# A change to a kernel

A Trainium2 kernel in raw Bass. Each change is traced through the code before it is run; then its result is given, and at the end why.

## The inputs

The reference program's inputs, by name, type and shape:

~~~text
L0_attn_x: float32 [8, 256, 128]
L0_attn_Wq: float32 [1024, 128]
L0_attn_Wk: float32 [1024, 128]
L0_attn_Wv: float32 [2048, 128]
L0_attn_Wb: float32 [16, 128]
L0_attn_Wa: float32 [16, 128]
L0_attn_A_log: float32 [16]
L0_attn_dt_bias: float32 [16]
L0_attn_Wo: float32 [128, 2048]
L0_attn_conv_q: float32 [1024, 4]
L0_attn_conv_k: float32 [1024, 4]
L0_attn_conv_v: float32 [2048, 4]
L0_ffn_weight: float32 [128, 128]
L1_attn_wq: float32 [128, 128]
L1_attn_wk: float32 [32, 128]
L1_attn_wv: float32 [32, 128]
L1_attn_wo: float32 [128, 128]
L1_ffn_Wr: float32 [8, 128]
L1_ffn_Wg: float32 [8, 512, 128]
L1_ffn_Wu: float32 [8, 512, 128]
L1_ffn_Wd: float32 [8, 128, 512]
~~~

## The kernel

This version passes the check below. Parts that the changes do not touch are left out, as marked.

~~~python
import concourse.bass as bass
from concourse import mybir
from contextlib import ExitStack
F32 = mybir.dt.float32
BF16 = mybir.dt.bfloat16
ALU = mybir.AluOpType
ACT = mybir.ActivationFunctionType
AX = mybir.AxisListType
NB, T, D = 8, 256, 128
H, DK, DV = 16, 64, 128
NE, DFF = 8, 512
NP = NB // 2
# ... lines 13 to 16 left out
NN = NP * NG
RK = 10
LAG = 9
NTL = (4 * 128 * 2 + 127 * NE) // 128
NWT = 4
# ... lines 22 to 24 left out
def program(nc, x_d, wqkv_d, conv_d, wab_d, gate_d, wo_d, sgn_d, awq_d, awk_d, awv_d, awo_d,
            wr_d, wall_d, acst_d, ident_d, bmask_d, emask_d, lmask_d, sel_d, reset_d, tri_d, amask_d, disp_d, out_d):
    with ExitStack() as ctx:
# ... lines 28 to 51 left out
        CS = SM[:, 5632:5888].rearrange("p (q k h) -> p q k h", q=NP, k=4)
        gate = SM[0:80, 6400:6405]
        EX = SM[:, 0:3072].rearrange("p (i t) -> p i t", i=6)
        ahead = nc.dram_tensor("ahead", (NP, H, 2, 2, 256), F32, kind="Internal").ap()
# ... lines 56 to 84 left out
        WT = [KQf[:, 1536 * i:1536 * i + 1536] for i in range(NWT)]
# ... lines 86 to 96 left out
        XS = WQ[:, 0:128 * NTL].rearrange("p (k d) -> p k d", d=128)
        XE = WQ[:, 2048:2048 + 128 * NTL]
# ... lines 99 to 105 left out
        EK = WQ[:, 5344:5344 + NTL]
        T84 = WQ[:, 5360:5392].rearrange("p (e k) -> p e k", e=8)
        T88 = WQ[:, 5392:5456].rearrange("p (a b) -> p a b", a=8)
        TK8 = WQ[:, 5456:5456 + 8 * NTL].rearrange("p (k e) -> p k e", e=8)
# ... lines 110 to 112 left out
        xs = nc.dram_tensor("xs", (128 * NTL, 128), F32, kind="Internal").ap()
        ys = nc.dram_tensor("ys", (128 * NTL, 128), F32, kind="Internal").ap()
        AMf = flat(AMt[:, :, :, :, :])
        HB = [AMf[:, 4096 + i * 512:4608 + i * 512] for i in range(4)]
        YS = AMf[:, 6144:6144 + 128 * NTL].rearrange("p (k d) -> p k d", d=128)
# ... lines 118 to 136 left out
        CB = sb("CB", [128, 4, 8])
# ... lines 138 to 163 left out
        s_rp, s_rd, s_re, s_ps = (sem(f"s_{n}") for n in ("rp", "rd", "re", "ps"))
        s_z, s_sc, s_xl, s_xp, s_xc, s_yc, s_yd, s_yg = (sem(f"s_{n}") for n in ("z", "sc", "xl", "xp", "xc", "yc", "yd", "yg"))
        s_wt = [sem(f"s_wt{i}") for i in range(NWT)]
        s_g, s_u, s_rg, s_h, s_dn, s_xe = (sem(f"s_{n}") for n in ("g", "u", "rg", "h", "dn", "xe"))
        def ct_of(t):
            return (1 - t % 2) * 8 + (t // 2) % 8
        def squares_of(t):
            return (et, vc)[t // 2 % 2][:, t % 2, :] if t < NK0 else kc[:, t % 2, :]
        def ky_of(t):
            return (ky, vy)[t // 2 % 2 if t < NK0 else 0][:, t % 2]
        def kc_of(t):
            return (kc, qb)[t // 2 % 2 if t < NK0 else 0][:, t % 2, :]
        def kbank(t):
            return bank[t % 2 if t < NK0 else 3 - t % 2]
        def vbank(v):
            return bank[2 * (v % 2)]
        def obank(n, hh):
            return bank[1 if hh and n < NN - 3 else 6]
        def wbank(n, hh):
            return bank[1 if hh and n < NN - 3 else 4]
        def gbank(q):
            return bank[(3, 2, 1)[q % 3]]
        def wide(b):
            return b[:, :].rearrange("p (j n) -> p j n", j=NJ)
        def mask(lv, q):
            return lmask[q, lv:lv + 1, :].to_broadcast([q.stop - q.start, NJ, 64])
        def N4(n):
            return AMt[:, n % 3].rearrange("p h b (c n) -> p (h b) c n", c=3)
        def OT(n):
            return Vt[:, n % 4].rearrange("p h t n -> p h (t n)")
        ALL = slice(0, 128)
        NORMS = [(a, p, 4 * p, 4, xT[:, p % 3, :]) for a, p in
                 (("l0", 0), ("l0", 1), ("l0", 2), ("sg", 0), ("l0", 3), ("sg", 1), ("sg", 2))]
        NORMS += [("at", 0, 0, 4, xT[:, 2, :]), ("sg", 3, 12, 4, xT[:, 0, :]), ("at", 1, 4, 4, xT[:, 2, :])]
        for p in range(NP):
            NORMS.append(("ex", p, 4 * p, 4, xT[:, (p + 1) % 2, :]))
            if p + 2 < NP:
                NORMS.append(("at", p + 2, 4 * p + 8, 4, xT[:, 2, :]))
        NI = {(a, i): k for k, (a, i, _, _, _) in enumerate(NORMS)}
        GAP = {}
        for p in range(NP):
            if p:
                GAP[NG * p + 2] = ("gates", p)
            if 1 <= p < NP - 1:
                GAP[NG * p + 7] = ("norm", ("l0", p + 1))
            if p < NP - 1:
                GAP[NG * p + 21] = ("norm", ("sg", p))
                GAP[NG * p + 22] = ("signed", p)
        for p in range(1, NP):
            GAP[NG * (p + 1)] = ("sources", p)
        GAP[NN + LAG - 1] = ("norm", ("at", 0))
        assert len(GAP) == 4 * NP - 1
        def gap(s, kind):
            k, v = GAP[s] if s in GAP else (None, None)
            return v if k == kind else None
        GROUPS = [(g, c) for g in range(4) for c in range(2)]
        BSTEPS = [(0, g, 0) for g in range(4)] + [(1, g, m0) for g in range(4) for m0 in (0, 2)]
        STEPS = [("norm", 0), ("kv", 0)] + [("q", r) for r in range(4)] + [("max", k) for k in range(12)]
        STEPS += [("turn", k) for k in range(4)] + [("exp", a) for a in range(6)] + [("sum", 0), ("exp", 6), ("pv", 0)]
        STEPS += [("exp", a) for a in range(7, 12)] + [("sum", 1), ("pv", 1), ("fin", 0)]
        DSTEPS = [(0, g, 0) for g in range(4)] + [(1, g, t) for g in range(4) for t in range(2)]
        SH, NA = 8, 40
# ... lines 226 to 234 stand in the diff
        NORM_AT = {NA * q + 33: ("at", q + 1) for q in range(NP - 1)}
        MORE = {NN + LAG: (0, 8), NN + LAG + 1: (8, 10), NN + LAG + 2: (18, 8)}
        DRAIN = 26
        def step(it, ch):
            q, i = (it - SH * ch) // NA, (it - SH * ch) % NA
            return (q,) + STEPS[i] if 0 <= q < NP and i < len(STEPS) else (0, "none", 0)
        USE5 = []
        for it in range(NIT):
            if it in NORM_EX:
                USE5.append(NORM_EX[it])
            if behind(it, R1) is not None:
                USE5.append(("router", behind(it, R1)))
            if behind(it, R3) is not None:
                USE5.append(("places", behind(it, R3)))
            for ch in range(2):
                q, kind, k = step(it, ch)
                if kind in ("kv", "sum", "fin"):
                    USE5.append((kind, 2 * q + ch, k))
            if it in NORM_AT:
                USE5.append(NORM_AT[it])
        def bank5(j):
            return bank[5] if j > 1 else bank[3]
        def bankP(q, ch):
            return bank[6 + ch] if q or ch else bank[2]
        def read5(use):
            if use[0] in ("at", "ex"):
                return s_nxT, NI[use] + 1
            if use[0] == "router":
                return s_rd, ND * use[1] + 1
            if use[0] == "places":
                return s_rd, ND * use[1] + 24
            return s_b5, len([u for u in USE5[:USE5.index(use) + 1] if u[0] in ("kv", "sum", "fin")])
        def free5(use):
            i = USE5.index(use)
            return read5(USE5[i - 1]) if i else (s_am, 6 * NN)
        NS_SET = 9
        ND = 32
        NSU = 29
        NK0 = 2 * LAG + 2
        block = ctx.enter_context(nc.Block())
        @block.sync
        def _(e):
            e.dma_start(X[:, :, :], x_d.rearrange("b (c p) d -> p (b c) d", p=128)).then_inc(l_x, 16)
            e.dma_start(ident[:, :], ident_d).then_inc(l_id, 16)
            e.dma_start(conv[:, :, :], conv_d).then_inc(l_cv, 16)
            e.dma_start(wqkv, wqkv_d).then_inc(l_wq, 16)
            e.dma_start(wab[:, :], wab_d).then_inc(l_wab, 16)
            e.dma_start(gate[:, 0:3], gate_d).then_inc(l_gate, 16)
            e.dma_start(sel[:, :], sel_d).then_inc(l_sel, 16)
            e.dma_start(emask[:, :], emask_d).then_inc(l_msk, 16)
            e.dma_start(bmask[:, :], bmask_d).then_inc(l_msk, 16)
            e.dma_start(lmask[:, :, :], lmask_d[:, 4:6, :]).then_inc(l_msk, 16)
            e.dma_start(reset, reset_d).then_inc(l_rs, 16)
            e.dma_start(wo, wo_d).then_inc(l_wo, 16)
            e.dma_start(acst[:, :], acst_d).then_inc(l_as, 16)
            e.dma_start(sgn[:, :], sgn_d).then_inc(l_as, 16)
            def lengths(p):
                e.wait_ge(s_gs, p + 1)
                for k in range(2):
                    e.dma_start(ahead[p, :, :, k, :], gn[32 * k + 32:32 * k + 48, :].rearrange("h (b t) -> h b t", b=2)).then_inc(s_row, 16)
                e.wait_ge(s_row, 32 * p + 32)
            def spread(n, i):
# ... lines 297 to 316 left out
            def weights():
                e.wait_ge(s_gk, 3 * (NN - 2))
                for dst, src in ((flat(awq), awq_d), (flat(awk), awk_d), (awv, awv_d), (wr, wr_d), (flat(tri), tri_d), (amask, amask_d),
                                 (flat(awo), awo_d)):
                    e.dma_start(dst, src).then_inc(l_aw, 16)
# ... lines 322 to 325 left out
            for k in range(0, NTL, 2):
                m = min(2, NTL - k)
                e.dma_start(xs.rearrange("(p r) d -> p r d", p=128)[:, k:k + m, :],
                            idle[:, 0:256 * m].bitcast(F32).rearrange("p (r d) -> p r d", d=128)).then_inc(s_z, 16)
            for n in range(NN):
# ... lines 331 to 335 left out
                if n == NN - 3: weights()
            e.wait_ge(s_gk, 3 * NN)
            e.dma_start(disp, disp_d).then_inc(l_dp, 16)
            def rows_in(p):
                e.wait_ge(s_sc, 128 * p + 128)
                e.wait_ge(s_xp, 4 * p)
                for b in range(4):
                    w = min(4, NTL - 4 * b)
                    e.dma_start(XS[:, 4 * b:4 * b + w, :],
                                xs[512 * b:512 * b + 128 * w, :].rearrange("(k s) d -> s k d", s=128)).then_inc(s_xl, 16)
            def result(p, k):
                e.wait_ge(s_yc, NTL * p + k + 1)
# ... lines 348 to 355 left out
            for p in range(NP):
                rows_in(p)
                for k in range(NTL):
                    result(p, k)
                    if p and k == 3: put(p - 1)
            put(NP - 1)
            e.wait_ge(s_out, 16 * NT)
        @block.tensor
        def _(e):
# ... lines 365 to 375 left out
            def gap_wait(s):
                p = gap(s, "gates")
                if p is not None:
                    e.wait_ge(s_gd, 7 * p + 2)
                key = gap(s, "norm")
                if key is not None:
                    e.wait_ge(s_nxT, NI[key] + 1)
                p = gap(s, "signed")
                if p is not None:
                    e.wait_ge(s_sgx, p + 1)
                p = gap(s, "sources")
                if p is not None:
# ... lines 388 to 619 left out
            def att(ch, it):
# ... lines 621 to 624 left out
                if kind == "kv":
                    if q:
                        e.wait_ge(s_dc[ch], 2 * q)
                    elif ch:
                        e.wait_ge(s_gn, NP)
# ... lines 630 to 725 left out
            def places(p):
                if p == 0:
                    e.wait_ge(l_dp, 16)
                e.wait_ge(s_rd, ND * p + 11)
                e.wait_ge(*free5(("places", p)))
                e.matmul(bank[5][:, 0:32], ahead_of, SEL[:, :, :].rearrange("p t e -> p (t e)"), start=True, stop=False, skip_group_check=True)
                for t in range(3):
                    e.matmul(bank[5][:, 8 * t + 8:32].rearrange("p (t e) -> p t e", e=8), all_ones,
                             SEL[:, t:t + 1, :].to_broadcast([128, 3 - t, 8]), start=False, stop=t == 2, skip_group_check=True)
                for t in range(4):
                    ins = e.matmul(bank[5][:, 32:40], all_ones, SEL[:, t, :], start=t == 0, stop=t == 3, skip_group_check=True)
                ins.then_inc(s_ps, 1)
            def turn(p):
                e.wait_ge(s_xl, 64 * p + 64)
                if p:
                    e.wait_ge(s_rg, NTL * p)
                    e.wait_ge(s_h, NTL * p)
                else:
                    e.wait_ge(s_vV, 2 * NN)
                    e.wait_ge(s_dc[0], 2)
                    e.wait_ge(*read5(("fin", 1, 0)))
                for b in range(4):
                    for k in range(4 * b, min(4 * b + 4, NTL)):
                        ins = e.transpose(bank[b][:, (k % 4) * 128:(k % 4) * 128 + 128], XS[:, k, :], ident[:, :])
                    ins.then_inc(s_xp, 1)
            def gate_mm(p, k):
                f = NTL * p + k
                if k == 0:
                    e.wait_ge(s_xc, 4 * p + 4)
                e.wait_ge(s_wt[f % NWT], 16 * (f // NWT) + 16)
                if f >= 2:
                    e.wait_ge(s_rg, f - 1)
                for jj in range(4):
                    ins = e.matmul(bank[f % 2][:, jj * 128:jj * 128 + 128], WT[f % NWT][:, jj * 128:jj * 128 + 128],
                                   XE[:, 128 * k:128 * k + 128], start=True, stop=True)
                ins.then_inc(s_g, 1)
            def up_mm(p, k):
                f = NTL * p + k
                if f >= 2:
                    e.wait_ge(s_h, f - 1)
                for jj in range(4):
                    ins = e.matmul(bank[2 + f % 2][:, jj * 128:jj * 128 + 128], WT[f % NWT][:, 512 + jj * 128:640 + jj * 128],
                                   XE[:, 128 * k:128 * k + 128], start=True, stop=True)
                ins.then_inc(s_u, 1)
            def down_mm(p, k, part):
                f = NTL * p + k
                if part[0] == 0:
                    if f:
                        e.wait_ge(s_yc, f)
                    else:
                        e.wait_ge(s_sgx, NP)
                    e.wait_ge(s_h, f + 1)
                for jj in part:
                    ins = e.matmul(bank[4][:, (f % 4) * 128:(f % 4) * 128 + 128], HB[f % 4][:, jj * 128:jj * 128 + 128],
                                   WT[f % NWT][:, 1024 + jj * 128:1152 + jj * 128], start=jj == 0, stop=jj == 3)
                if part[-1] == 3:
                    ins.then_inc(s_dn, 1)
            def expert(p, n):
                k = n // 2
                if n == 2 * NTL:
                    down_mm(p, NTL - 1, range(4))
                elif n % 2 == 0:
                    gate_mm(p, k)
                    if k: down_mm(p, k - 1, range(2))
# ... lines 790 to 795 stand in the diff
                if behind(it, R1) is not None:
                    router(behind(it, R1))
                if behind(it, R3) is not None:
                    places(behind(it, R3))
# ... lines 800 to 811 stand in the diff
            def more(s, k):
                first, n = MORE[s] if s in MORE else (0, 0)
                if k < n:
                    iteration(first + k)
            for s in range(LAG, NN + LAG + 3):
                g, i, j, w = s - LAG, s - LAG - 1, s - LAG - 2, s - LAG - 3
                has_k, has_g, has_i, has_j, has_w = LAG < s < NN, 0 <= g < NN, 0 <= i < NN, 0 <= j < NN, w >= 0
                has_p = LAG <= s < NN - 1
                if has_g: gram(g, 0)
                if g == NN: vtr(2 * g - 1)
                more(s, 0)
                if has_j: inv_a(j, 1)
                elif j < 0: fill(2)
                more(s, 1)
                if has_w: squares(w)
                more(s, 2)
                if has_g: gram(g, 1)
                if gap(s, "gates") is not None: gates(s // NG)
                if gap(s, "norm") is not None: norm(gap(s, "norm"), bank[0], s_vV, 2 * g - 1)
                if gap(s, "signed") is not None: signed_mm(gap(s, "signed"), bank[0], s_vV, 2 * g - 1)
                if gap(s, "sources") is not None: sources(gap(s, "sources"))
                if has_j: inv_b(j, 1)
                elif j < 0: fill(4)
                more(s, 3)
                if has_g: gram(g, 2)
                if 0 < g < NN: vtr(2 * g - 1)
                if has_j: inv_c(j)
                elif j < 0: fill(2)
                more(s, 4)
                if has_g: vproj(2 * g)
                if has_j: inv_d(j)
                elif j < 0: fill(2)
                if has_g: vproj(2 * g + 1)
                if has_k and s % NG == NG - 1: ksel(2 * s)
                if has_k and s % NG == NG - 1: ksel(2 * s + 1)
                if has_w: wout(w, 0)
                elif w < 0: fill(2)
                if has_j: solve1(j)
                elif j < 0: fill(2)
                more(s, 5)
                if has_k and s % NG < NG - 1: ksel(2 * s)
                if has_k and s % NG < NG - 1: ksel(2 * s + 1)
                if has_w: wout(w, 1)
                elif w < 0: fill(2)
                if has_p: kproj(2 * s + 2)
                if has_j: solve2(j)
                elif j < 0: fill(2)
                more(s, 6)
                if has_i: inv_a(i, 0)
                if has_p: kproj(2 * s + 3)
                elif has_g: fill(4)
                if has_j: solve3(j)
                elif j < 0: fill(2)
                more(s, 7)
                if has_i: inv_b(i, 0)
                if has_j: out(j, 0)
                elif j < 0: fill(2)
                more(s, 8)
                if has_g: vtr(2 * g)
                if has_j: out(j, 1)
                more(s, 9)
            for it in range(DRAIN, NIT):
                iteration(it)
                if it == DRAIN + 1:
                    norm(("sg", NP - 1), bank[5], s_yfo, NN)
                if it == DRAIN + 3:
                    signed_mm(NP - 1, bank[4], s_x, 8 * NN)
        @block.scalar
        def _(e):
# ... lines 881 to 1046 left out
            def relu(p, k):
                f = NTL * p + k
# ... lines 1049 to 1052 left out
            def ycopy(p, k):
                f = NTL * p + k
                e.wait_ge(s_dn, f + 1)
                if p:
                    e.wait_ge(s_yd, 16 * NTL * p)
                e.activation(YS[:, k, :], bank[4][:, (f % 4) * 128:(f % 4) * 128 + 128], ACT.Copy).then_inc(s_yc, 1)
            def expert(p, n):
                k = n // 2
                if n == 2 * NTL:
                    ycopy(p, NTL - 1)
# ... lines 1063 to 1070 left out
            def iteration(it):
                if it in NORM_EX:
                    norm(NORM_EX[it])
                if behind(it, R5) is not None:
                    turn(behind(it, R5))
                att(0, it)
                if it in ITEMS:
                    expert(*ITEMS[it])
                if behind(it, 2) is not None:
                    e.wait_ge(s_rd, ND * behind(it, 2) + 3)
# ... lines 1081 to 1088 left out
            for s in range(LAG, NN + LAG + 3):
# ... lines 1090 to 1099 left out
                if gap(s, "norm") is not None: norm(gap(s, "norm"))
                if gap(s, "sources") is not None: sources(gap(s, "sources"))
# ... lines 1102 to 1110 left out
                if gap(s, "gates") is not None: gates1(s // NG)
# ... lines 1112 to 1119 left out
                if gap(s, "gates") is not None: gates2(s // NG)
# ... lines 1121 to 1135 left out
            for it in range(DRAIN, NIT):
                iteration(it)
                if it == DRAIN + 1:
                    norm(("sg", NP - 1))
        @block.vector
        def _(e):
# ... lines 1142 to 1164 left out
            def norm2(key):
# ... lines 1166 to 1174 left out
                if key == ("ex", NP - 1):
                    e.wait_ge(s_sc, 128 * (NP - 1))
# ... lines 1177 to 1366 left out
                mx3 = MXf[ch].rearrange("p (y g) -> p y g", g=2)
                e.wait_ge(s_bx[ch], 12 * q + 12)
                e.tensor_scalar(MXf[ch], MXf[ch], -1.0, None, ALU.mult).then_inc(s_tp[ch], 1)
                e.wait_ge(s_tp[ch], 2 * q + 1)
                e.tensor_copy(to(0), mx3).then_inc(s_cm[ch], 1)
                e.wait_ge(s_cm[ch], 3 * q + 1)
                e.tensor_tensor(mx3, mx3, to(0), ALU.subtract).then_inc(s_tp[ch], 1)
                e.wait_ge(s_tp[ch], 2 * q + 2)
                e.tensor_copy(to(1), mx3).then_inc(s_cm[ch], 1)
                e.wait_ge(s_cm[ch], 3 * q + 2)
                e.tensor_tensor(to(2), mx3, to(1), ALU.subtract).then_inc(s_cm[ch], 1)
            def att(ch, it):
                q, kind, k = step(it, ch)
                j = 2 * q + ch
                b, b5 = bankP(q, ch), bank5(j)
                if kind == "kv":
                    if q == 0 and ch == 0:
                        e.wait_ge(s_one, 2)
                        e.wait_ge(s_vtr, 2 * NN)
                    e.wait_ge(s_ak[ch], q + 1)
                    if q:
                        e.wait_ge(s_a1[ch], 5 * q - 4)
                    e.tensor_tensor(kb[ch], b[:, :], acst[:, 4:5].to_broadcast([128, 512]), ALU.add).then_inc(s_akb[ch], 1)
                    e.wait_ge(s_akv[ch], q + 1)
                    e.tensor_copy(VZ[ch][:, :, :, 0:8], b5[:, 0:64].rearrange("p (c g d) -> p c g d", c=2, g=4)).then_inc(s_b5, 1)
                    split1(q, ch, 0)
                elif kind == "q":
                    split1(q, ch, k + 1)
                    split2(q, ch, k)
                elif kind == "max":
                    if k == 0:
                        split2(q, ch, 4)
                    c, g, m0 = BSTEPS[k]
                    per = 4 // (c + 1)
                    e.wait_ge(s_bm[ch], 12 * q + k + 1)
                    e.tensor_reduce(MX[ch][:, c, g // 2, m0:m0 + per, g % 2], b[:, :].rearrange("p (m t) -> p m t", m=per),
                                    AX.X, ALU.max).then_inc(s_bx[ch], 1)
                    if k == 11:
                        top(q, ch)
                elif kind == "turn":
                    e.wait_ge(s_ct[ch], 4 * q + k + 1)
                    q3 = QT[ch][:, k // 2, 2 * (k % 2):2 * (k % 2) + 2, :].rearrange("p m t -> p (m t)")
                    e.tensor_tensor(q3, q3, b[:, :], ALU.add).then_inc(s_cq[ch], 1)
                elif kind == "sum":
                    e.wait_ge(s_sm[ch], 2 * q + k + 1)
                    e.reciprocal(RC[ch], b5[:, :]).then_inc(s_b5, 1)
                elif kind == "pv":
                    e.wait_ge(*read5(("sum", j, k)))
                    e.wait_ge(s_dv[ch], 2 * q + k + 1)
                    if q:
                        e.wait_ge(s_eo[ch], q)
                    e.tensor_tensor(CT[ch][:, k, :], b[:, :], RC[ch], ALU.mult).then_inc(s_dc[ch], 1)
                elif kind == "fin":
                    e.wait_ge(s_eo[ch], q + 1)
                    e.tensor_tensor(X[:, 2 * j:2 * j + 2, :], X[:, 2 * j:2 * j + 2, :], b5[:, 0:256].rearrange("p (t n) -> p t n", t=2),
                                    ALU.add).then_inc(s_b5, 1)
            def router(p):
                a = ND * p
                if p == 0:
                    e.wait_ge(l_aw, 112)
                e.wait_ge(s_rp, p + 1)
                e.tensor_copy(LG[:, :, :], bank[5][:, 0:32].rearrange("p (t e) -> p t e", t=4)).then_inc(s_rd, 1)
                e.wait_ge(s_rd, a + 1)
# ... lines 1430 to 1436 stand in the diff
                e.tensor_reduce(S1[:, :], SC[:, :, :], AX.X, ALU.add).then_inc(s_rd, 1)
                e.wait_ge(s_rd, a + 4)
                e.reciprocal(S1[:, :], S1[:, :]).then_inc(s_rd, 1)
                e.wait_ge(s_rd, a + 5)
                e.tensor_tensor(SC[:, :, :], SC[:, :, :], S1[:, :].unsqueeze(2).to_broadcast([128, 4, 8]), ALU.mult).then_inc(s_rd, 1)
                e.wait_ge(s_rd, a + 6)
                other = SC[:, :, :].unsqueeze(2).to_broadcast([128, 4, 8, 8])
# ... lines 1444 to 1454 stand in the diff
                e.tensor_reduce(C, CMP, AX.X, ALU.add).then_inc(s_rd, 1)
                e.wait_ge(s_rd, a + 10)
# ... lines 1457 to 1462 stand in the diff
                e.tensor_reduce(S1[:, :], C, AX.X, ALU.add).then_inc(s_rd, 1)
                e.wait_ge(s_rd, a + 13)
                e.tensor_scalar(S1[:, :], S1[:, :], 1.1920928955078125e-07, None, ALU.add).then_inc(s_rd, 1)
                e.wait_ge(s_rd, a + 14)
                e.reciprocal(S1[:, :], S1[:, :]).then_inc(s_rd, 1)
                e.wait_ge(s_rd, a + 15)
                e.tensor_tensor(C, C, S1[:, :].unsqueeze(2).to_broadcast([128, 4, 8]), ALU.mult).then_inc(s_rd, 1)
                e.wait_ge(s_rd, a + 16)
                e.tensor_tensor(M01, R01, C.unsqueeze(1).to_broadcast([128, 2, 4, 8]), ALU.mult).then_inc(s_rd, 1)
                e.wait_ge(s_rd, a + 17)
                e.tensor_reduce(WAB[:, p % 2], M01, AX.X, ALU.add).then_inc(s_rd, 1)
            def places(p):
                a = ND * p
                pos = bank[5][:, 0:32].rearrange("p (t e) -> p t e", t=4)
                e.wait_ge(s_ps, p + 1)
                e.tensor_tensor(T84, bank[5][:, 32:40].unsqueeze(2).to_broadcast([128, 8, 4]),
                                kv128.unsqueeze(1).to_broadcast([128, 8, 4]), ALU.is_gt).then_inc(s_rd, 1)
                e.wait_ge(s_rd, a + 19)
                e.tensor_reduce(TL, T84, AX.X, ALU.add).then_inc(s_rd, 1)
                e.wait_ge(s_rd, a + 20)
                e.tensor_tensor(T88, TL.unsqueeze(1).to_broadcast([128, 8, 8]), tri[:, 0], ALU.mult).then_inc(s_rd, 1)
                e.wait_ge(s_rd, a + 21)
                e.tensor_reduce(ST8, T88, AX.X, ALU.add).then_inc(s_rd, 1)
# ... lines 1486 to 1491 stand in the diff
                e.tensor_reduce(SF, M01, AX.X, ALU.add).then_inc(s_rd, 1)
                e.wait_ge(s_rd, a + 26)
                e.tensor_copy(SLOT[:, p % 2], SF).then_inc(s_rd, 1)
                e.tensor_tensor(TK8, EN.unsqueeze(1).to_broadcast([128, NTL, 8]),
                                kvs[:, 0:NTL].unsqueeze(2).to_broadcast([128, NTL, 8]), ALU.is_le).then_inc(s_rd, 1)
                e.wait_ge(s_rd, a + 28)
                e.tensor_reduce(EK, TK8, AX.X, ALU.add).then_inc(s_rd, 1)
                e.wait_ge(s_rd, a + 29)
                e.tensor_scalar(EK, EK, NE - 1.0, 128.0, ALU.min, ALU.mult).then_inc(s_rd, 1)
                e.wait_ge(s_rd, a + 30)
                e.tensor_scalar(EK, EK, pidx, None, ALU.add).then_inc(s_rd, 1)
                e.wait_ge(s_rd, a + 31)
                e.tensor_copy(ROW[:, p % 2, 0:NTL], EK).then_inc(s_rd, 1)
            def turn(p):
                for b in range(2, 4):
                    w = 128 * min(4, NTL - 4 * b)
                    e.wait_ge(s_xp, 4 * p + b + 1)
                    e.tensor_copy(XE[:, 512 * b:512 * b + w], bank[b][:, 0:w]).then_inc(s_xc, 1)
            def hidden(p, k):
                f = NTL * p + k
                e.wait_ge(s_rg, f + 1)
                e.wait_ge(s_u, f + 1)
                if f >= 4:
                    e.wait_ge(s_dn, f - 3)
                e.tensor_tensor(HB[f % 4], bank[2 + f % 2][:, :], RG[f % 4], ALU.mult).then_inc(s_h, 1)
            def total(p):
                e.wait_ge(s_yg, 128 * p + 128)
                for a in range(2):
                    for k in range(4):
                        if a:
                            e.wait_ge(s_xe, 8 * p + k + 1)
                        t = 4 * p + k
                        e.scalar_tensor_tensor(X[:, t, :], YG[:, a, k, :], WAB[:, p % 2, a, k:k + 1], X[:, t, :],
                                               ALU.mult, ALU.add).then_inc(s_xe, 1)
            def iteration(it):
                if it + 3 in NORM_EX:
                    p = NORM_EX[it + 3][1]
                    for ch in range(2):
                        e.wait_ge(*read5(("fin", 2 * p + ch, 0)))
                    norm(("ex", p))
                if it + 1 in NORM_EX:
                    norm2(NORM_EX[it + 1])
                if it + 5 in NORM_AT:
                    norm(NORM_AT[it + 5])
                if it + 2 in NORM_AT:
                    norm2(NORM_AT[it + 2])
                att(0, it)
# ... lines 1539 to 1547 stand in the diff
                    hidden(ITEMS[it][0], ITEMS[it][1] // 2)
                att(1, it)
                if behind(it, R6) is not None:
                    total(behind(it, R6))
            def more(s, k):
                first, n = MORE[s] if s in MORE else (0, 0)
                if k < n:
                    iteration(first + k)
            e.wait_ge(l_as, 32)
            STEP_AT = {3: (0,), 4: (1,), 5: (2,), 6: (3,), 7: (4,)}
            for s in range(LAG, NN + LAG + 3):
                g, i, j, w = s - LAG, s - LAG - 1, s - LAG - 2, s - LAG - 3
                has_k, has_g, has_i, has_j, has_w = LAG < s < NN, 0 <= g < NN, 0 <= i < NN, 0 <= j < NN, w >= 0
                has_p = LAG <= s < NN - 1
                has_l, p = s % NG == 0 and LAG < s <= NN, s // NG - 1
                has_e = s % NG == NG - 1 and LAG < s < NN
                has_n = s % NG == NG - 1 and s + 1 < NN
                if has_l: lengths2(p)
                if has_k: kconv(2 * s, [0, 1])
                if has_g: am(g, 0)
                if has_g: am(g, 1)
                more(s, 0)
                if has_j: inv_p(j, 1)
                if has_k: kconv(2 * s, [2])
                more(s, 1)
                if 0 < g < NN: vfin(2 * g - 1)
                if has_g: am(g, 2)
                if has_g: am(g, 3)
                if has_w and not has_g: rms(w)
                more(s, 2)
                if gap(s, "gates") is not None: gates1(s // NG)
                if has_j: inv_y(j, 1)
                if gap(s, "signed") is not None: signed(gap(s, "signed"), bank[0])
                if has_k: kconv(2 * s + 1, [0])
                if has_w and has_g: rms(w)
                if has_k: kconv(2 * s + 1, [1])
                more(s, 3)
                if has_k: kconv(2 * s + 1, [2])
                if has_g: am(g, 4)
                if has_k: kfin(2 * s)
                if has_g: am(g, 5)
                if has_k: kfin(2 * s + 1)
                more(s, 4)
                if has_i: inv_t(i)
                if gap(s + 1, "norm") is not None: norm2(gap(s + 1, "norm"))
                if has_i: inv_0(i)
                if has_w: wout(w, 0)
                if has_e: lengths1(s // NG)
                more(s, 5)
                if has_g: vconv(2 * g)
                if has_j and has_g and not has_p: solve2(j)
                if has_w: wout(w, 1)
                if has_j and not (has_g and not has_p): solve2(j)
                more(s, 6)
                if has_i: inv_p(i, 0)
                more(s, 7)
                if LAG < s < NN and s % NG in STEP_AT:
                    for k in STEP_AT[s % NG]: gates2(s // NG, k)
                if gap(s + 2, "norm") is not None: norm(gap(s + 2, "norm"))
                if has_g: vfin(2 * g)
                if has_g: vconv(2 * g + 1)
                if has_i: inv_y(i, 0)
                more(s, 8)
                if g == NN - 1: vfin(2 * g + 1)
                more(s, 9)
            norm(("sg", NP - 1))
            for it in range(DRAIN, NIT):
                iteration(it)
                if it == DRAIN:
                    norm2(("sg", NP - 1))
                if it == DRAIN + 3:
                    signed(NP - 1, bank[4])
        @block.gpsimd
        def _(e):
# ... lines 1622 to 1648 left out
                    e.wait_ge(s_su, c)
                    e.tensor_tensor(sub[:, :, 0:k, k + 1:16], sub[:, :, 0:k, k + 1:16], tmp[:, :, 0:k, 0:15 - k],
                                    ALU.subtract).then_inc(s_su, 1)
            def masks(n):
                em = emask[:, :].rearrange("p (k t) -> p k t", k=2)
                for i in range(6):
                    e.wait_ge(s_ring[i // 4], (64 if i < 4 else 32) * (n + 1))
                    if i < 4:
                        x = EX[:, i, :].rearrange("p (k t) -> p k t", k=2)[:, :, 0:128]
                        e.tensor_tensor(x, x, em, ALU.add).then_inc(s_mk, 1)
                    else:
                        x = EX[:, i, :].rearrange("p (b k t) -> p b k t", b=2, k=2)
                        e.tensor_tensor(x, x, em.unsqueeze(1).to_broadcast([128, 2, 2, 128]), ALU.add).then_inc(s_mk, 1)
            norm(("l0", 1))
            masks(0)
            for s in range(LAG, NN + LAG + 3):
                g, w = s - LAG, s - LAG - 3
                if gap(s + 1, "norm") is not None:
                    norm(gap(s + 1, "norm"))
                if w >= 0:
                    e.wait_ge(s_r1, w + 1)
                    if w:
                        e.wait_ge(s_x, 8 * w)
                    e.tensor_tensor(RR[:, 1, :, :], RR[:, 0, :, :], nh[:, :].rearrange("p (t h) -> p t h", t=4), ALU.pow).then_inc(s_r2, 1)
                if g == NN - 1:
                    e.wait_ge(s_exp, 6 * NN)
                    e.memset(SM[:, 0:2048], 0.0).then_inc(s_one, 1)
                    e.memset(SM[:, 4608:5120], 0.0).then_inc(s_one, 1)
                if g + 1 < NN: masks(g + 1)
                if g < NN: substitute(g)
            e.wait_ge(s_r2, NN)
            def scatter(p):
                e.wait_ge(s_rd, ND * p + 27)
                e.wait_ge(s_z, 16 * ((NTL + 1) // 2))
                e.wait_ge(s_xl, 64 * p)
                for t in range(4):
                    for a in range(2):
                        e.indirect_dma_start(out=xs, out_offset=bass.IndirectOffsetOnAxis(ap=SLOT[:, p % 2, a, t:t + 1], axis=0),
                                             in_=xn[:, t, :], in_offset=None).then_inc(s_sc, 16)
            def weights(p, tiles):
                e.wait_ge(s_rd, ND * p + 32)
                for k in tiles:
                    f = NTL * p + k
                    if f >= NWT:
                        e.wait_ge(s_dn, f - NWT + 1)
                    else:
                        e.wait_ge(s_gk, 3 * NN)
                    e.indirect_dma_start(out=WT[f % NWT], out_offset=None, in_=wall_d,
                                         in_offset=bass.IndirectOffsetOnAxis(ap=ROW[:, p % 2, k:k + 1], axis=0)).then_inc(s_wt[f % NWT], 16)
            def back(p):
                e.wait_ge(s_yd, 16 * NTL * (p + 1))
                if p:
                    e.wait_ge(s_xe, 8 * p)
                for a in range(2):
                    for t in range(4):
                        e.indirect_dma_start(out=YG[:, a, t, :], out_offset=None, in_=ys,
                                             in_offset=bass.IndirectOffsetOnAxis(ap=SLOT[:, p % 2, a, t:t + 1], axis=0)).then_inc(s_yg, 16)
            for key in (("sg", NP - 1), ("at", 1)):
                norm(key)
            norm(("ex", 0))
            for p in range(NP):
                scatter(p)
# ... lines 1711 to 1719 stand in the diff
    import concourse.bacc as _bacc
    from concourse import mybir as _mybir
    from concourse.bass_utils import run_bass_kernel_spmd as _run
    i = {k: np.asarray(v) for k, v in inputs.items()}
    c = np.ascontiguousarray
    f4 = np.float32
    r = np.arange(128)
    arrays = {
        "x": i["L0_attn_x"],
        "wqkv": np.concatenate([i["L0_attn_Wq"].T, i["L0_attn_Wk"].T, i["L0_attn_Wv"].T], axis=1),
        "conv": np.concatenate([i["L0_attn_conv_q"], i["L0_attn_conv_k"], i["L0_attn_conv_v"]]).reshape(32, 128, 4).transpose(1, 0, 2),
        "wo": i["L0_attn_Wo"].T.reshape(16, 128, 128).transpose(1, 0, 2),
        "sgn": i["L0_ffn_weight"].T,
        "awq": i["L1_attn_wq"].T.reshape(128, 2, 2, 4, 8).transpose(0, 1, 3, 2, 4).reshape(128, 128),
        "awk": i["L1_attn_wk"].T,
        "awv": i["L1_attn_wv"].T,
        "wr": i["L1_ffn_Wr"].T,
        "wall": np.concatenate([i["L1_ffn_Wg"].transpose(0, 2, 1), i["L1_ffn_Wu"].transpose(0, 2, 1),
                                i["L1_ffn_Wd"].transpose(0, 2, 1).reshape(8, 4, 128, 128).transpose(0, 2, 1, 3).reshape(8, 128, 512)],
                               axis=2).reshape(1024, 1536),
    }
    s, t = r[:, None], r[None, :]
    lm = np.zeros((128, 6, 64), f4)
    for lv in range(6):
        m = 1 << lv
        a, b = (s % 64) // m, t[:, :64] // m
        lm[:, lv, :] = (a % 2 == 1) & (b == a - 1)
    lm[:, 0, :] = (s % 2 == 0) & (t[:, :64] == s % 64 + 1)
    sel = (np.arange(30)[None, :] - 14 == s // 64).astype(f4)
    wab = np.zeros((128, 96), f4)
    gate = np.zeros((80, 3), f4)
    for o, sign in ((0, 1), (32, -1), (64, -1)):
        wab[:, o:o + 16] = i["L0_attn_Wa"].T
        gate[o:o + 16] = np.stack([i["L0_attn_A_log"], i["L0_attn_dt_bias"], np.full(16, sign, f4)], axis=1)
    wab[:, 80:96] = i["L0_attn_Wb"].T
    reset = np.ones((80, 512), f4)
    reset[:, ::256] = 0
    e = np.arange(8)
    tri = np.stack([e[None, :] < e[:, None], e[None, :] > e[:, None]]).astype(f4)
    part = np.array([[0, 0, 1, 0, 2, 1], [0, 1, 0, 2, 0, 1]])
    acst = np.zeros((128, 5), f4)
    for k in range(96):
        row = 64 * (k // 48) + k % 48
        for side in range(2):
            j = part[side, k % 48 // 8]
            acst[row, 2 * side:2 * side + 2] = [-1.0 * (j >= 1), -1.0 * (j >= 2)]
    acst[[48, 49, 50, 112, 113, 114], 4] = 1
    arrays |= {
        "acst": acst,
        "ident": np.eye(128, dtype=f4),
        "bmask": -(s % 64 // 16 == t[:, :64] // 16).astype(f4),
        "emask": np.concatenate([np.where(t <= s, f4(-1e30), f4(0)), np.where(t < s, f4(-1e30), f4(0))], axis=1),
        "lmask": lm,
        "sel": sel,
        "wab": wab,
        "gate": gate,
        "reset": reset,
        "disp": np.concatenate([s < t, np.ones((128, 128)), np.broadcast_to(np.arange(16), (128, 16)), s,
                                np.broadcast_to(128 * np.arange(4), (128, 4))], axis=1).astype(f4),
        "tri": np.broadcast_to(tri, (128, 2, 8, 8)).reshape(128, 128),
    }
    for k in ("awq", "awk"):
# ... lines 1782 to 1799 left out
~~~

## The check

Each version is built for the chip and then run in the instruction-level simulator with its race detector on. The run must end, and the outputs must be finite and agree with the reference within bounds. A version can fail by a data race, a semaphore race, a deadlock, NaN or inf, wrong values, a read of memory that it has not written, or a refusal by the build. The simulator fills memory that was never written with NaN and refuses most reads of bytes that still belong to an earlier tile. The race detector takes semaphore waits and drains, with what follows from them, as order. Queue order serves between TensorE's matmuls and transposes, except in the row-tile case below; on another engine it does not order a compute instruction's write after an earlier compute instruction's read, whatever the distance. It also counts as data races, when nothing orders them, two engines on one PSUM bank and 32-partition quadrant, reads included; two matmuls from different row tiles of one tiling mode into one bank and quadrant; and two Pool instructions in which different Q7 cores both read or both write the same 16 partitions, the cores being counted from each operand's start partition. A wait on an engine's compute instruction covers its earlier compute instructions. Most reads of SBUF or PSUM bytes last written under another tensor's name are refused, padding included.

## Change 1, to the kernel above

~~~diff
--- before.py
+++ after.py
@@ -226,9 +226,9 @@
         ITEMS = {}
         for p in range(NP):
             for k in range(2 * NTL + 1):
-                ITEMS[NA * (p + 1) + 37 + k] = (p, k)
+                ITEMS[NA * (p + 1) + 39 + k] = (p, k)
         NORM_EX = {NA * (p + 1) + 10: ("ex", p) for p in range(NP)}
-        R1, R2, R3, R4, R5, R6 = 1, 3, 6, 7, 26, 68
+        R1, R2, R3, R4, R5, R6 = 1, 3, 7, 9, 28, 70
         NIT = NA * NP + 10 + R6 + 1
         def behind(it, k):
             return NORM_EX[it - k][1] if it - k in NORM_EX else None
@@ -790,6 +790,8 @@
                 else:
                     up_mm(p, k)
                     if k: down_mm(p, k - 1, range(2, 4))
+            def idle_at(it):
+                return NA + 39 < it < NA * NP + 8 and it not in ITEMS and behind(it, R5) is None
             def iteration(it):
                 if it in NORM_EX:
                     norm(NORM_EX[it], bank[5], *free5(NORM_EX[it]))
@@ -800,12 +802,12 @@
                 if behind(it, R5) is not None:
                     turn(behind(it, R5))
                 att(0, it)
-                if 0 < it < NA + 13:
+                if 0 < it < NA + 38 or idle_at(it):
                     warm()
                 if it in ITEMS:
                     expert(*ITEMS[it])
                 att(1, it)
-                if DRAIN <= it < NA + 13:
+                if DRAIN <= it < NA + 38:
                     warm()
                 if it in NORM_AT:
                     norm(NORM_AT[it], bank[5], *free5(NORM_AT[it]))
@@ -1430,7 +1432,7 @@
                 e.tensor_reduce(S1[:, :], LG[:, :, :], AX.X, ALU.max).then_inc(s_rd, 1)
                 e.wait_ge(s_rd, a + 2)
                 e.tensor_tensor(LG[:, :, :], LG[:, :, :], S1[:, :].unsqueeze(2).to_broadcast([128, 4, 8]), ALU.subtract).then_inc(s_rd, 1)
-            def router2(p):
+            def shares(p):
                 a = ND * p
                 C = CB[:, :, :]
                 e.wait_ge(s_re, p + 1)
@@ -1444,11 +1446,15 @@
                 own = SC[:, :, :].unsqueeze(3).to_broadcast([128, 4, 8, 8])
                 e.tensor_tensor(CMP, other, own, ALU.is_ge)
                 e.tensor_tensor(CM2, other, own, ALU.is_gt).then_inc(s_rd, 1)
+            def ranks(p):
+                a = ND * p
                 e.wait_ge(s_rd, a + 7)
                 for t in range(4):
                     e.tensor_tensor(CMP[:, t], CMP[:, t], tri[:, 0], ALU.mult)
                     ins = e.tensor_tensor(CM2[:, t], CM2[:, t], tri[:, 1], ALU.mult)
                 ins.then_inc(s_rd, 1)
+            def best(p):
+                a, C = ND * p, CB[:, :, :]
                 e.wait_ge(s_rd, a + 8)
                 e.tensor_tensor(CMP, CMP, CM2, ALU.add).then_inc(s_rd, 1)
                 e.wait_ge(s_rd, a + 9)
@@ -1457,6 +1463,8 @@
                 e.tensor_scalar(R01[:, 0], C, 0.0, None, ALU.is_equal)
                 e.tensor_scalar(R01[:, 1], C, 1.0, None, ALU.is_equal)
                 e.tensor_scalar(SEL, C, 1.5, None, ALU.is_lt).then_inc(s_rd, 1)
+            def mixture(p):
+                a, C = ND * p, CB[:, :, :]
                 e.wait_ge(s_rd, a + 11)
                 e.tensor_tensor(C, SEL, SC[:, :, :], ALU.mult).then_inc(s_rd, 1)
                 e.wait_ge(s_rd, a + 12)
@@ -1486,6 +1494,8 @@
                 e.wait_ge(s_rd, a + 22)
                 e.tensor_tensor(EN, ST8, TL, ALU.add).then_inc(s_rd, 1)
                 e.scalar_tensor_tensor(SL, ST8.unsqueeze(1).to_broadcast([128, 4, 8]), 128.0, pos, ALU.mult, ALU.add).then_inc(s_rd, 1)
+            def rows(p):
+                a = ND * p
                 e.wait_ge(s_rd, a + 24)
                 e.tensor_tensor(M01, R01, SL.unsqueeze(1).to_broadcast([128, 2, 4, 8]), ALU.mult).then_inc(s_rd, 1)
                 e.wait_ge(s_rd, a + 25)
@@ -1539,9 +1549,17 @@
                 if behind(it, R1) is not None:
                     router(behind(it, R1))
                 if behind(it, R2) is not None:
-                    router2(behind(it, R2))
+                    shares(behind(it, R2))
+                if behind(it, R2 + 1) is not None:
+                    ranks(behind(it, R2 + 1))
+                if behind(it, R2 + 2) is not None:
+                    best(behind(it, R2 + 2))
+                if behind(it, R3 + 1) is not None:
+                    mixture(behind(it, R3 + 1))
                 if behind(it, R4) is not None:
                     places(behind(it, R4))
+                if behind(it, R4 + 1) is not None:
+                    rows(behind(it, R4 + 1))
                 if behind(it, R5) is not None:
                     turn(behind(it, R5))
                 if it in ITEMS and ITEMS[it][1] % 2 and ITEMS[it][1] < 2 * NTL:
@@ -1711,9 +1729,9 @@
                 weights(p, range(0, NWT))
                 if p: back(p - 1)
                 if p + 2 < NP: norm(("at", p + 2))
-                weights(p, range(NWT, 9))
+                weights(p, range(NWT, 7))
                 if p + 1 < NP: norm(("ex", p + 1))
-                weights(p, range(9, NTL))
+                weights(p, range(7, NTL))
             back(NP - 1)
 def kernel(**inputs):
     import numpy as np
~~~

### Trace

1. The diff, hunk by hunk.
 - ITEMS start 37 -> 39. R3 6 -> 7, R4 7 -> 9, R5 26 -> 28, R6 68 -> 70, so NIT follows.
 - Tensor gains `idle_at`. `warm()` runs up to `it < NA + 38` (was 53) and in idle iterations.
 - Vector `router2` splits into `shares`, `ranks`, `best`, `mixture`. `places` loses its tail to `rows`. They touch `s_rd`, CMP, CM2, C, R01, SEL, M01, WAB, SLOT, ROW and bank 5.
 - The vector iteration calls these at offsets R2=3, 4, 5, R3+1=8, R4=9, R4+1=10.
 - Pool splits the weight loads at 7 instead of 9.

2. Numbers. NTL = (1024 + 1016)//128 = 15, so a pass has 31 items. NORM_EX(p) is at 40(p+1)+10. Turn(p) is at 40(p+1)+38 and items run from 40(p+1)+39 to 40(p+1)+69. For p=0: norm 50, turn 78, items 79..109. For p=1: 90, 118, 119..149. For p=3: 170, 198, 199..229, total 240. NIT = 160+10+70+1 = 241, so `total(3)` at 240 runs. Turn(p) comes after the last item of p-1 (40(p+1)+29). No ITEMS keys collide.

3. `s_rd` count. Router gives a+1..a+3. Shares gives a+4 (sum), a+5, a+6, a+7 (CM2). Ranks waits a+7 and gives a+8. Best gives a+9, a+10, a+11. Mixture waits a+11 and gives a+12 to a+18. Places gives a+19 to a+24, the last from SL. Rows waits a+24 and gives a+25, a+26, a+27 (SLOT), a+28 to a+32. The total is 32 = ND and the order of offsets 1, 3, 4, 5, 8, 9, 10 is the order of the counts. Scatter's +27 and weights' +32 still name SLOT and ROW. Each new function defines the `a` and `C` it uses; `ranks` and `rows` need no C. Closed.

4. Bank 5: does the wider gap between tensor `places` (+7) and vector `places` (+9) deadlock? `read5` for places is a+24, so any bank 5 use by the tensor between them waits for vector iteration +9, while the vector's att would wait for that use. At 40(p+1)+17, 18, 19 chain 0 has i = 17, 18, 19 (max, turn, turn) and chain 1 has i = 9, 10, 11 (max). None is kv (1), sum (28, 36) or fin (38). NORM_AT lies at 40q+33. So no use falls in the gap; the next is chain 0's sum at +28. Tensor `places` waits `s_rd` a+11, given by `best` at +5. No cycle.

5. Does any buffer change under the longer span? Between +5 and +10 only att instructions come between on the vector, and those printed write kb, VZ, MX, `to(0)` to `to(2)`, QT, RC, CT and X. SEL is read by tensor at +7 and only read by mixture. R01 is read at +8 and +10, rewritten a pass later. M01 is written by mixture (read at a+18) and by rows after its wait for a+24, which covers earlier vector instructions.

6. WAB and SLOT parity. `total(p-2)` now runs at 40(p-1)+80 = 40(p+1)+0. Mixture(p) writes the same WAB half at 40(p+1)+18. Its wait on a+17 names a vector instruction later than that total, so it covers total's reads. SLOT half p%2 is read by `back(p-2)`, whose `s_yg` total has waited for before rows(p) at +20. ROW's old reads ended before the experts of p-2 did. Closed.

7. Pool order, the likeliest cycle. In loop p Pool must pass weights(p, 4..6) before `norm(("ex", p+1))`. Tile 6 waits `s_dn` >= 15p+3, that is the down product of tile 2, finished at item n=7: 40(p+1)+46 = 40(p+2)+6. Vector calls `norm` at 40(p+2)+7 and `norm2` at +9; tensor's norm is at +10. So Pool is freed at +6. With 9 kept, tile 8 would need tile 4's down product at n=11, iteration +10, behind the norm; the new 7 is what prevents that. Then tile 7 waits for 15p+4 (n=9, +8) and is needed at n=14, +13. In p=0: down of tile 2 at 86, norm2 at 89, gate of tile 7 at 93.

8. Pool's `norm(("at", p+2))` stands behind `back(p-1)`, which waits `s_yd` >= 240p. The last `ycopy` of pass p-1 is at 40p+69 = 40(p+1)+29. Vector's norm2 for it is at 40(p+1)+31, and tensor uses it at +33. Tensor's last down product at +29 waits only `s_h` from vector item n=29 at +28 and `s_yc` of the tile before. Sync's `put(p-2)` stands before those results; the total it would need is at 40(p+1)+0, earlier. Two iterations of margin remain. No cycle.

9. `back(p)` itself: in loop p+1 it comes after weights(p+1, 0..3), which need 15(p+1) down products, at 40(p+2)+29; total(p) is at 40(p+3)+0. weights(p+1, 4) follow, needed at n=8, 40(p+2)+47. Closed. The fin wait before the ex norm (chain 1 at 40(p+2)+6) also precedes +7.

10. `warm()`: its body is in lines left out, so its bank and operands are not visible. What bounds it? New trips are 53..77, and 110..117 and 150..157 inside `79 < it < 168`. In these trips the attention uses banks 5 to 7. If the bank is among 0 to 3: tensor's item n=30 did `e.wait_ge(s_h, f + 1)` with f = 15p+14, and `hidden` for it waited `s_rg`, so all gate and up results are read before trip 110. Turn iterations 78, 118, 158 are excluded, and 79, 119, 159 are in ITEMS, so warm never follows a transpose before `s_xc` is waited for. Before 78 the first turn follows warm on tensor's own queue, and the Trainium skill's PSUM page states that matmuls start and complete in program order.

11. Could the bank be 4? `ycopy` of tile 14 may still read bank 4 at trip 110, and that would collide. But the passing warm runs from iteration 1 on, beside the `wbank` use of bank 4 and, at iteration 29, `signed_mm(NP - 1, bank[4], ...)`, while `obank` and `wbank` clear bank 1 for n >= NN-3, just where MORE starts. That points to bank 1, without proof. Its operands likewise are not printed; should they lie in WQ or KQf, XS or WT DMAs would meet them after iteration 60. This cannot be settled from printed lines.

12. Expert waits. `relu`, `hidden`, `down_mm` and `ycopy` keep counts by f, unaffected by a shift of all items by two. Vector's hidden fires on the same ITEMS keys.

13. Weighing. Every count and order printed closes. The riskiest new access is warm's write in trips 110..117; the line that closes it for banks 0 to 3 is `e.wait_ge(s_h, f + 1)` in `down_mm`. The order of Pool's ex norm closes by `weights(p, range(NWT, 7))`. The forecast is a pass, with a data race in warm as the remaining risk.

Verdict before the run: it passes the check (chance of passing: 82 in 100).

### Result

The version passed the check. It also gave the right result on a Trainium2 chip.

## Why change 1 passed

A near version deadlocked:

~~~text
DeadlockException: Deadlock detected!
simulate(): machine quiescent with 5 timeline(s) still parked — deadlock:
  Core 0: PE waits for DVE, DVE waits for PL, PL waits for PE.
  Core 0: PE is stuck at I-8191 (EventSemaphore, just before kernel.py:374): s_nxn (Sem124) is 12 and must be >= 13. DVE I-17378 (TensorScalarPtr, kernel.py:1180) would add 1, but comes 4 instructions after I-17374, where DVE is stuck; 3 more instructions would add to it.
[cut]
~~~

From that version to this one:

~~~diff
--- before.py
+++ after.py
@@ -1730,7 +1730,7 @@
                 if p: back(p - 1)
                 if p + 2 < NP: norm(("at", p + 2))
-                weights(p, range(NWT, 9))
+                weights(p, range(NWT, 7))
                 if p + 1 < NP: norm(("ex", p + 1))
-                weights(p, range(9, NTL))
+                weights(p, range(7, NTL))
             back(NP - 1)
 def kernel(**inputs):
~~~

The weak point is Pool's order. Its part of `norm(("ex", p + 1))` stands behind a group of weight loads, and each reused slot waits `e.wait_ge(s_dn, f - NWT + 1)`. The change starts the items at `NA * (p + 1) + 39`, so for p=0 tile k's down product ends at iteration 79 + 2k + 3, the last tile's apart. The second ex norm is at 90: vector begins it at 87, calls `norm2` at 89, and tensor uses it at 90 before `expert`.

With `range(NWT, 9)` Pool must first load tile 8. That needs `s_dn` >= 5, tile 4's down product, which tensor issues at 90 behind that norm. Tensor waits for vector, vector for Pool, Pool for tensor: the ring in the near run's message. Its `s_nxn` "is 12 and must be >= 13" fits index 12 of `NORMS`, `("ex", 1)`. The cut message names no Pool instruction, so the `s_dn` wait is likely from the code.

With `range(NWT, 7)` the last load needs `s_dn` >= 3, tile 2's product at 86, so Pool reaches the norm in time. The kernel before the change kept 9 safely because its items began at 37: tile 4's product came at 88, before `norm2` at 89. The rule is from the code: one engine's program order against another's semaphore wait.

The trace in hindsight. The forecast was right. Step 7 decided it, and its prediction for the kept 9 is what the near run shows: tile 4's product at iteration +10, behind the norm.

Step 5 is false in "only att instructions come between on the vector". For p=1 the span is 95 to 100, and `hidden` runs in it at 96 and 98. It writes HB, so the conclusion stands.

Steps 10 and 11 rested on left-out lines: the body of `warm` is not printed, and bank 1 was a guess. The pass shows that the detector found no conflict there on this run, without naming the bank. The chip gave the right result as well.

To carry over. When a change delays the work that frees buffer slots, recount which refill loads stand before another engine's needed step in the same queue: where the last slot release they wait for comes from an engine that itself waits for that step, directly or through another engine, it must be issued before that engine blocks.
